# A change to a kernel

A Trainium2 kernel in raw Bass. Each change is traced through the code before it is run; then its result is given, and at the end why.

## The inputs

From the reference program:

~~~python
kernel_name = 'mk_hybrid_d1_jaxref_r4_a27b57'
~~~

The reference program's inputs, by name, type and shape:

~~~text
L0_attn_a_x: float32 [8, 512, 256]
L0_attn_a_Wq: float32 [256, 256]
L0_attn_a_Wkv: float32 [256, 256]
L0_attn_a_Wo: float32 [256, 256]
L0_attn_a_bo: float32 [256]
L0_attn_a_Wo0: float32 [256, 256]
L0_attn_a_bo0: float32 [256]
L0_attn_b_Wr: float32 [256, 256]
L0_attn_b_Wk: float32 [256, 256]
L0_attn_b_Wv: float32 [256, 256]
L0_attn_b_Wg: float32 [256, 256]
L0_attn_b_Wt: float32 [256, 256]
L0_attn_b_Wa: float32 [256, 256]
L0_attn_b_Wb: float32 [256, 256]
L0_attn_b_Wo: float32 [256, 256]
L0_attn_b_conv_w: float32 [256, 1, 4]
L0_attn_b_base_decay: float32 [256]
L0_attn_b_ln_weight: float32 [256]
L0_ffn_w_up: float32 [1024, 256]
L0_ffn_w_down: float32 [256, 1024]
~~~

## The kernel

This version passes the check below. Parts that the changes do not touch are left out, as marked.

~~~python
from contextlib import ExitStack
import numpy as np
import concourse.bass as bass
from concourse import mybir
F32 = mybir.dt.float32
F16 = mybir.dt.float16
BF16 = mybir.dt.bfloat16
ALU = mybir.AluOpType
ACT = mybir.ActivationFunctionType
AXX = mybir.AxisListType.X
B, L, D = 8, 512, 256
P = 128
H, HD = 16, 16
NT = L // P
# ... lines 15 to 22 left out
PIECE = WCH // 4
PIECES = 5
LN_EPS = 1e-5
STEPS = 8
RENORM = 4
CH = 64
NB = CH // STEPS
NCH = L // CH
# ... lines 31 to 45 left out
def build(nc, a_in, out):
    with ExitStack() as ctx:
# ... lines 48 to 54 left out
        ln_w = sb("ln_w", [P, D])
# ... lines 56 to 71 left out
        bank = [ctx.enter_context(nc.psum_tensor(f"bank{i}", [P, 512], F32)) for i in range(8)]
# ... lines 73 to 141 left out
        rs = sb("rs", [P, STEPS, HD], F32, late)
# ... lines 143 to 156 left out
        oss = sb("oss", [P, 3, B], F32, late)
        otmp = y[:, 1, :]
# ... lines 159 to 161 left out
        A = {n: sem("a_" + n) for n in (
            "bs ag ve sd rs xn xt xc pj rp zr v vs hiq lo qt qc kc s mx ex pt pce pco pv rd rx on ot oc op x1 x2").split()}
        F = {n: sem("f_" + n) for n in (
            "bs ag ve sd dn rs sc xn xt hi lo up g hh hl sq ss sm sr s1 s2 s3 dnm x").split()}
        C = {n: sem("c_" + n) for n in (
            "bs mc ag ve rs nm tz yn yt yc hal yd cv x1 pj ev tr rc").split()}
# ... lines 168 to 171 left out
        O = {n: sem("o_" + n) for n in "ov os t1 t1c gs gt gc pr sq ln sd dn rs t x".split()}
        Z = {n: sem("z_" + n) for n in "rs os t1 goa god gt gc pr sq rt dn iv".split()}
# ... lines 174 to 178 left out
        def turned_rows(pe, q, k):
# ... lines 180 to 185 left out
            last.then_inc(F["xt"], 1)
        def high_half(act, q, k):
            act.wait_ge(F["xt"], q * KD + 2 - k)
            if q >= 2:
                act.wait_ge(F["up"], (q - 1) * NF)
            act.activation(xh[:, q % 2, 0, k, :], bank[k][:, :], ACT.Copy).then_inc(F["hi"], 1)
# ... lines 192 to 197 left out
        def ffn_pe(pe, i):
            def up(q, n):
# ... lines 200 to 205 left out
                for part in range(2):
                    for k in range(KD):
                        last = pe.matmul(bank[2 + n % 2][:, :], wup[:, k, n * P:(n + 1) * P], xh[:, q % 2, part, k, :],
                                         start=(part == 0 and k == 0), stop=(part == 1 and k == KD - 1))
                last.then_inc(F["up"], 1)
            def down(t):
                q, e = divmod(t, NF)
                pe.wait_ge(F["hh"], t + 1)
                pe.wait_ge(F["hl"], t + 1)
                if e == 0 and q >= 2:
                    pe.wait_ge(F["x"], (q - 1) * NT)
                if e == 0 and q in (B, B + 1):
                    pe.wait_ge(O["t"], NT * B - 2 * (B + 1 - q))
                    pe.wait_ge(Z["sq"], B - 2 * (B + 1 - q))
                for u in range(NT):
                    for part in range(2):
                        last = pe.matmul(bank[4 + q % 2 * 2 + u // 2][:, u % 2 * D:u % 2 * D + D],
                                         hh[:, t % 2, part, u * P:(u + 1) * P], wdn[:, e, :],
                                         start=(e == 0 and part == 0 and u % 2 == 0), stop=(e == NF - 1 and part == 1),
# ... lines 225 to 248 left out
        def ffn_act(act, i):
# ... lines 250 to 252 left out
            for q in range(i * B, i * B + B):
                for n in range(NF):
# ... lines 255 to 258 left out
                    act.activation(h[:, t % 2, :], bank[2 + n % 2][:, :], ACT.Gelu, scale=1.0 / HI_X).then_inc(F["g"], 1)
# ... lines 260 to 263 left out
                    act.activation(hh[:, t % 2, 0, :], h[:, t % 2, :], ACT.Copy, scale=HI_H).then_inc(F["hh"], 1)
# ... lines 265 to 297 left out
        def ffn_dve(dve, i):
# ... lines 299 to 307 left out
            def add_rows(q, us):
                dve.wait_ge(F["dnm"], q * NF + NF)
                for u in us:
                    xt = x[:, tile(q, u), :]
# ... lines 312 to 397 left out
                    pool.tensor_tensor(tile_columns(1), tile_columns(0), inverse[:, :, 0], ALU.pow).then_inc(C["rs"], 1)
# ... lines 399 to 448 left out
        TURN = {1: 0, 0: 1, 2: 2, 3: 3}
        def convolved(n):
            return {0: 1, 1: 0, 2: 2, 4: 3}.get(n)
# ... lines 452 to 457 left out
        def beside(n):
            return (n // 2 + 1 if n % 2 == 0 and n < 2 * NT - 2 else None,
                    n + 1 if -1 <= n < NCH - 1 else None,
                    n - 1 if 1 <= n <= NCH else None,
                    (n - 3) // 2 if n % 2 == 1 and n >= 3 else None)
        NLC, NLW = 16 * 8, 16 * (6 + B)
        @block.tensor
        def _(pe):
# ... lines 466 to 598 left out
            def project(n, m, g):
# ... lines 600 to 607 left out
                for e in range(2):
                    for k in range(KD):
                        last = pe.matmul(bank[dst][:, e * PB * H:(e + 1) * PB * H],
                                         yT[:, (pc // 2) % 2, k, pc % 2, 4 * g + 2 * e:4 * g + 2 * e + 2, :
                                            ].rearrange("p w t -> p (w t)"),
                                         wcat[:, k, bass.ds(m * (PB * H), PB * H)],
                                         start=(k == 0), stop=(k == KD - 1), skip_group_check=True)
                last.then_inc(C["pj"], 1)
            def row_sums(it, half, oc_done):
                for e in range(2):
                    pe.wait_ge(T[e]["u"], it * STEPS)
                pe.wait_ge(S["rse"], it)
# ... lines 620 to 625 left out
            def turn_pairs(n, m):
                i = beside(n)[1] * NB + m
# ... lines 628 to 638 left out
            for m in range(B):
# ... lines 640 to 643 left out
                last.then_inc(C["yt"], 1)
            pe.wait_ge(C["yd"], B)
            for m in range(NB + 1):
                if m == 1:
                    pe.wait_ge(F["x"], B * NT)
                if m < NB:
# ... lines 650 to 654 left out
            for n in range(NCH):
                yt, pc, oc, ot = beside(n)
                cv = convolved(n)
                if yt is not None:
                    if yt >= 1:
                        pe.wait_ge(O["gc"], max(yt - 2, 0) * B)
                        pe.wait_ge(O["x"], max(yt - 2, 0) * B)
# ... lines 662 to 668 stand in the diff
                        project(n, m, 0)
                        if 0 <= n < NCH:
                            row_sums(n * NB + m, 1 - half, m + (n - 1) * NB if oc is not None else 0)
                        if yt is not None:
                            pe.wait_ge(C["yn"], yt * B + m + 1)
                            pe.wait_ge(C["yc"], TURN[yt] * B + m)
                            for k in range(KD):
                                last = pe.transpose(bank[5][:, k * P:(k + 1) * P], y[:, 0, k * P:(k + 1) * P], ident[:, :])
                            last.then_inc(C["yt"], 1)
                        if ot is not None:
                            pe.wait_ge(O["gs"], ot * B + m + 1)
                            pe.wait_ge(O["gc"], ot * B + m)
                            for k in range(KD):
                                last = pe.transpose(bank[5][:, k * P:(k + 1) * P], gos[:, k * P:(k + 1) * P], ident[:, :])
                            last.then_inc(O["gt"], 1)
                        project(n, m, 1)
                        if cv is not None:
# ... lines 686 to 692 stand in the diff
                                    last = pe.matmul(bank[6][:, k * P:(k + 1) * P],
                                                     rows[:, k, tap:tap + P],
                                                     dconv[:, tap, k, :], start=(tap == 0), stop=(tap == 3),
                                                     skip_group_check=True)
# ... lines 697 to 703 stand in the diff
                        if pc is not None:
                            turn_pairs(n, m)
                        if oc is not None:
                            pe.wait_ge(O["os"], oc * NB + m + 1)
                            pe.wait_ge(O["t1c"], oc * NB + m)
                            rows = (oc % 2) * CH
                            for e in range(2):
                                last = pe.matmul(bank[7][rows:rows + CH, e * P:(e + 1) * P], ovs[:, e, :], ident[:, :],
                                                 start=True, stop=True, skip_group_check=True)
# ... lines 713 to 719 stand in the diff
                    c = (m % 2 * 2 + e) * P
                    last = pe.matmul(bank[4 + m // 2][CH:2 * CH, c:c + P], ovs_all[:, 2 * m + e, :], ident[:, :],
                                     start=True, stop=True, skip_group_check=True)
# ... lines 723 to 727 left out
            for m in range(B + 1):
# ... lines 729 to 731 left out
                        last = pe.transpose(bank[2 + m % 2][:, k * P:(k + 1) * P], go[:, 1, m, k * P:(k + 1) * P], ident[:, :])
                    last.then_inc(Z["gt"], 1)
                if m >= 1:
# ... lines 735 to 741 stand in the diff
                    last.then_inc(Z["pr"], 1)
            ffn_pe(pe, 1)
        @block.scalar
        def _(act):
            def copy_rows(p, k):
                act.wait_ge(A["xt"], p * KD + k + 1)
                act.wait_ge(A["pj"], p * NT)
                act.activation(xnT[:, k, :], bank[3][:, :], ACT.Copy).then_inc(A["xc"], 1)
            def split_heads(p, par_p, u):
# ... lines 751 to 754 left out
                act.activation(V[:, par_p, u, :, 0:3 * HD].rearrange("p j (e d) -> p j e d", d=HD)[:, :, 0:3:2, :],
                               zr[:, u % 2, 1, :, :].rearrange("p (j e) d -> p j e d", e=2), ACT.Copy).then_inc(A["v"], 1)
                act.activation(qk4[:, u % 2, 0, :, 0:4:2, :],
                               zr[:, u % 2, 0, :, :].unsqueeze(2).to_broadcast([P, H, 2, HD]),
                               ACT.Copy).then_inc(A["hiq"], 1)
                act.activation(qk4[:, u % 2, 1, :, 0:2, :],
                               zr[:, u % 2, 1, :, :].unsqueeze(2).to_broadcast([P, H, 2, HD]),
                               ACT.Copy).then_inc(A["hiq"], 1)
            def copy_heads(p, par_p, u, w):
                act.wait_ge(A["qt"], p * (2 * NT) + 2 * u + w + 1)
                src = bank[0][:, :].bitcast(F16).rearrange("p (h t) -> p h t", t=P)
                if w == 0:
                    act.activation(qT[:, par_p, :, u * P:(u + 1) * P], src, ACT.Copy).then_inc(A["qc"], 1)
                else:
                    act.activation(kT[:, par_p, :, SEG + u * P:SEG + (u + 1) * P], src, ACT.Copy).then_inc(A["kc"], 1)
# ... lines 770 to 780 left out
            def copy_probs(b, t):
# ... lines 782 to 784 left out
                act.activation(probT[:, t % 2, :, :], bank[4 + t % 2][:, :].rearrange("p (i t) -> p i t", t=P),
                               ACT.Copy).then_inc(A["pco"], 1)
            def copy_norms(b, u):
                act.wait_ge(A["ot"], b * NT + u + 1)
                act.wait_ge(A["on"], b * NT + u)
                act.activation(rdT[:, :], bank[1][:, 0:D], ACT.Copy).then_inc(A["oc"], 1)
# ... lines 791 to 795 left out
            def batch(b, par_b, more, rows):
                nxt, par_n = b + 1, 1 - par_b
                for w in range(4, UB + 4):
# ... lines 799 to 809 left out
                    if (w - 5) % 3 == 0 and b * PIECES + (w - 5) // 3 < 4 * B:
                        c, piece = divmod(b * PIECES + (w - 5) // 3, 4)
                        part = lane[:, piece * PIECE:(piece + 1) * PIECE]
# ... lines 813 to 850 left out
            def normalise(n, m):
                yt = beside(n)[0]
# ... lines 853 to 855 left out
                act.activation(y[:, 0, :], x[:, bass.ds(m * NT + yt, 1), :].squeeze(1), ACT.Identity,
                               bias=ln_b[:, 2, bass.ds(m * NT + yt, 1)],
                               scale=ln_b[:, 1, bass.ds(m * NT + yt, 1)]).then_inc(C["yn"], 1)
            def evacuate_features(n, m):
                yt, _, _, ot = beside(n)
                if yt is not None:
                    slot = (m % 4) * 2 + m // 4
                    act.wait_ge(C["yt"], yt * B + m + 1)
                    act.wait_ge(C["cv"], TURN[yt] * B + m)
                    act.activation(yTs[:, :, 3:], bank[5][:, 0:D].rearrange("p (k t) -> p k t", t=P),
                                   ACT.Copy).then_inc(C["yc"], 1)
                    if yt >= 1:
                        act.activation(yTs[:, :, 0:3], yT[:, 1 - yt % 2, :, 1, bass.ds(slot, 1), CH - 3:].squeeze(2),
                                       ACT.Copy).then_inc(C["hal"], 1)
                    act.wait_ge(C["yc"], TURN[yt] * B + m + 1)
                    act.activation(yT[:, yt % 2, :, :, bass.ds(slot, 1), :].squeeze(3),
                                   yTs[:, :, 3:].rearrange("p k (s t) -> p k s t", t=CH), ACT.Copy).then_inc(C["yd"], 1)
                if convolved(n) == 0:
                    slot = (m % 4) * 2 + m // 4
                    act.wait_ge(C["cv"], TURN[0] * B + m)
                    act.activation(yTz[:, :, 3:].rearrange("p k (s t) -> p k s t", t=CH), yT[:, 0, :, :, slot, :],
                                   ACT.Copy).then_inc(C["yc"], 1)
                if ot is not None:
                    act.wait_ge(O["gt"], ot * B + m + 1)
                    act.wait_ge(O["pr"], ot * B + m)
                    act.activation(goT[:, :, :], bank[5][:, 0:D].rearrange("p (k t) -> p k t", t=P),
                                   ACT.Copy).then_inc(O["gc"], 1)
            def stage_outputs(n, m):
                oc = beside(n)[2]
                if oc is not None:
                    act.wait_ge(O["ov"], oc * NB + NB + 1)
                    act.wait_ge(O["t1"], oc * NB + m)
                    act.activation(ovs[:, :, :], ov[:, (oc % 2) * CH:(oc % 2) * CH + CH, bass.ds(m * 2, 2)].rearrange("p t e -> p e t"),
                                   ACT.Copy).then_inc(O["os"], 1)
            def stage_batch(n, m):
                ot = beside(n)[3]
                if ot is not None:
                    act.wait_ge(O["gt"], ot * B + m)
                    act.activation(gos[:, :], go[:, ot % 2, bass.ds(m, 1), :].squeeze(1), ACT.Copy).then_inc(O["gs"], 1)
            def evacuate_outputs(n, m):
                oc = beside(n)[2]
                if oc is None:
                    return
                act.wait_ge(O["t1"], oc * NB + m + 1)
                rows = (oc % 2) * CH
                act.activation(go[rows:rows + CH, (oc // 2) % 2, :, :].rearrange("p b (h i) -> p (b h) i", i=HD)[
                    :, :, bass.ds(m * 2, 2)].rearrange("p q i -> p i q"),
                    bank[7][rows:rows + CH, 0:2 * P].rearrange("p (i q) -> p i q", i=2), ACT.Copy).then_inc(O["t1c"], 1)
            def output_rms(n, m, part):
                ot = beside(n)[3]
                if ot is None:
                    return
                i = ot * B + m
                if part == 0:
                    act.wait_ge(O["pr"], i + 1)
                    act.wait_ge(O["dn"], i)
                    act.activation(osq, bank[6][:, 0:D].rearrange("p (k t) -> p k t", t=P), ACT.Square, accum_out=oss[:, 0, 0:1]).then_inc(O["sq"], 1)
                else:
                    act.wait_ge(O["sq"], i + 1)
# ... lines 915 to 920 stand in the diff
                act.activation(kkar[:, g, :, :], stg[:, half, g * RENORM:(g + 1) * RENORM, TKKA, :],
                               ACT.Copy).then_inc(S["ka"], 1)
            def stage_kv(half, row):
                act.activation(stg[:, half, :, TK:TV + 1, :].rearrange("p t q i -> p t (q i)"),
                               R[:, bass.ds(row, STEPS), QK * HD:(QV + 1) * HD], ACT.Copy).then_inc(G["kv"], 1)
            def retention(part, k, row):
                if part == 0:
                    act.wait_ge(G["e2"], k)
                    act.activation(wtmp[:, :, :], R[:, bass.ds(row, STEPS), QW * HD:(QW + 1) * HD], ACT.Exp).then_inc(G["e1"], 1)
                else:
                    act.wait_ge(G["wd"], k + 1)
                    act.activation(wtmp[:, :, :], wtmp[:, :, :], ACT.Exp, scale=-1.0).then_inc(G["e2"], 1)
            def gates(part, k, row):
                if part == 0:
                    act.wait_ge(G["g2"], k)
                    act.activation(ge[:, :, :], R[:, bass.ds(row, STEPS), QR * HD:], ACT.Exp, scale=-1.0).then_inc(G["g1"], 1)
# ... lines 937 to 945 left out
            def factors(k, half):
                act.wait_ge(G["f2"], k + 1)
                act.wait_ge(O["ov"], k)
                act.activation(fac[:, :, :], gf[:, half, :, :], ACT.Exp, scale=-1.0).then_inc(G["fc"], 1)
            def row_sums(k):
                act.wait_ge(S["rsum"], k + 1)
                act.wait_ge(O["ov"], k)
                act.activation(rs[:, :, :], rsum.rearrange("p (t i) -> p t i", i=HD), ACT.Copy).then_inc(S["rse"], 1)
            def root(t1):
                for e in range(2):
                    act.wait_ge(T[e]["pn"], t1)
                act.activation(lnr.rearrange("p (e i) -> p e i", e=2), pn[:, :, 1, :], ACT.Ln, scale=1.0 / HD).then_inc(S["ln"], 1)
                act.wait_ge(S["ln"], t1)
                act.activation(rt, lnr, ACT.Exp, scale=0.5).then_inc(S["rt"], 1)
            def normalise_first(m):
                act.wait_ge(C["yt"], max(m - 1, 0))
                act.activation(y[:, m % 2, :], x[:, m * NT, :], ACT.Identity, bias=ln_b[:, 2, m * NT:m * NT + 1],
                               scale=ln_b[:, 1, m * NT:m * NT + 1]).then_inc(C["yn"], 1)
            def features_first(m):
                act.wait_ge(C["yt"], m + 1)
                act.activation(yT[:, 0, :, :, (m % 4) * 2 + m // 4, :],
                               bank[3 + m % 3][:, 0:D].rearrange("p (k s t) -> p k s t", k=KD, t=CH), ACT.Copy).then_inc(C["yd"], 1)
# ... lines 968 to 985 left out
            for n in range(NCH):
                yt, pc, oc, ot = beside(n)
                if n == 0:
                    act.wait_ge(C["rc"], NB * 2)
# ... lines 990 to 995 left out
                if yt is not None and yt >= 1:
                    act.wait_ge(C["yd"], yt * B)
                    act.wait_ge(C["hal"], max(yt - 2, 0) * B)
                    act.wait_ge(C["pj"], max(yt - 1, 0) * 4 * NB)
                if oc is not None:
                    act.wait_ge(O["gs"], max(oc // 2 - 1, 0) * B)
                for pair in range(NB // 2):
                    for half in range(2):
                        m = pair * 2 + half
                        t0 = n * CH + m * STEPS
                        it = n * NB + m
                        row_it = n % 2 * CH + m * STEPS
                        row_next = (n % 2 * CH + m * STEPS + STEPS) % (2 * CH)
                        for j in range(STEPS):
# ... lines 1010 to 1012 left out
                            if j == 0:
                                if m >= 1:
                                    evacuate_outputs(n, m - 1)
                                elif n >= 1:
                                    evacuate_outputs(n - 1, NB - 1)
                                normalise(n, m)
                                if m == 0 and ot is not None:
                                    act.wait_ge(O["t1c"], (2 * ot + 2) * NB)
                                stage_batch(n, m)
                            if j == 1:
                                gates(0, it, row_it)
                                stage_kv(1 - half, row_next)
                                retention(1, it + 1, row_next)
                            if j == 2:
                                evacuate_projection(n, m, 0)
                            if j == 3:
                                factors(it, 1 - half)
                                evacuate_features(n, m)
                            if j == 4:
                                row_sums(it)
                                evacuate_projection(n, m, 1)
# ... lines 1034 to 1044 stand in the diff
                            if j == 0:
                                if n + 1 < NCH:
                                    act.wait_ge(C["rc"], (n + 1) * NB * 2 - 2 + 2 * m)
                                else:
                                    act.wait_ge(C["rc"], NCH * NB * 2)
                                act.wait_ge(G["wc"], it + 1)
                                retention(0, it + 1, row_next)
                            if j == 4:
                                gates(1, it, row_it)
                            if t1 < L and (j + 1) % RENORM == 1:
                                beside_sums(t1 + 1)
                                act.wait_ge(S["sg"], t1)
                                act.wait_ge(G["f2"], it + (j + 1) // RENORM)
                                log_norms(0 if j + 1 > RENORM else 1)
                            if t1 < L and (j + 1) % RENORM == 2:
# ... lines 1060 to 1063 left out
                                act.wait_ge(G["ka"], it + 1 + g)
# ... lines 1065 to 1072 left out
            evacuate_outputs(NCH - 1, NB - 1)
            act.wait_ge(O["ov"], L // STEPS + 1)
            for part in range(2):
                i8 = slice(part * HD // 2, (part + 1) * HD // 2)
                act.activation(ovs_all[:, i8, :], ov[:, CH:2 * CH, i8].rearrange("p t i -> p i t"), ACT.Copy).then_inc(Z["os"], 1)
            act.preload_act_table_set("gelu_and_others")
            for c in (0, 2):
                act.wait_ge(Z["t1"], 2 * c + 2)
                act.activation(four_rows(c), four_sums(c), ACT.Copy).then_inc(Z["goa"], 1)
            for k in (1, 0):
                high_half(act, B, k)
            for m in range(B + 1):
                if m < B:
                    act.wait_ge(Z["gt"], m + 1)
                    act.wait_ge(Z["pr"], max(m - 1, 0))
                    act.activation(goT_pair[m % 2], bank[2 + m % 2][:, 0:D].rearrange("p (k t) -> p k t", t=P),
                                   ACT.Copy).then_inc(Z["gc"], 1)
                if m >= 1:
                    act.wait_ge(Z["pr"], m)
                    act.wait_ge(Z["sq"], max(m - 2, 0))
                    act.activation((osq, y[:, 0, :].rearrange("p (k t) -> p k t", t=P))[m % 2], bank[4 + (m - 1) % 4][:, 0:D].rearrange("p (k t) -> p k t", t=P), ACT.Square,
                                   accum_out=oss[:, 0, m - 1:m]).then_inc(Z["sq"], 1)
            ffn_act(act, 1)
        @block.vector
        def _(dve):
# ... lines 1098 to 1176 left out
            def add_residual(b, n0, u):
                dve.wait_ge(A["op"], b * NT + u + 1)
                xt = x[:, bass.ds(n0 + u, 1), :].squeeze(1)
                dve.tensor_tensor(xt, xt, bank[1][:, D:2 * D], ALU.add).then_inc(A["x1"], 1)
                dve.wait_ge(A["x1"], b * NT + u + 1)
                dve.tensor_tensor(xt, xt, bias_a[:, min(u, 1), :], ALU.add).then_inc(A["x2"], 1)
            def scan_lanes(s):
# ... lines 1184 to 1191 left out
                part = lane[:, piece * PIECE:(piece + 1) * PIECE]
# ... lines 1193 to 1292 left out
            dve.tensor_scalar(other_columns(ln_b[:, 0, :]), other_columns(mean_b[:, :, 1]), LN_EPS, None, ALU.add).then_inc(C["ve"], 1)
# ... lines 1294 to 1298 left out
            dve.memset(rs[:, :, :], 0.0).then_inc(ini, 1)
            dve.memset(R[:, 2 * CH - STEPS:, :], 0.0).then_inc(ini, 1)
            dve.memset(ov[:, 2 * CH - STEPS:, :], 0.0).then_inc(ini, 1)
            dve.memset(yTs[:, :, 0:3], 0.0).then_inc(ini, 1)
            dve.memset(yTz[:, :, 0:3], 0.0).then_inc(ini, 1)
            dve.wait_ge(C["rs"], 2)
# ... lines 1305 to 1317 stand in the diff
                    return
# ... lines 1319 to 1337 stand in the diff
                        m = pair * 2 + half
                        t0 = n * CH + m * STEPS
                        it = n * NB + m
                        for j in range(STEPS):
                            jj, g = j % RENORM, j // RENORM
                            t1 = t0 + (j + 1)
                            if jj == 0:
                                dve.wait_ge(S["kk"], it * 2 + (g + 1))
                                dve.wait_ge(S["ka"], it * 2 + (g + 1))
                            for e in range(2):
                                dve.wait_ge(T[e]["u"], t0 + j)
                                dve.tensor_tensor(ij(xs[:, e, 0, :]), ij(rows8(U[:, half if j else 1 - half, (j - 1) % STEPS, :], e)),
                                                  row(kkr[:, jj, :], i=HD // 2), ALU.mult).then_inc(T[e]["x"], 1)
                            for e in range(2):
                                dve.wait_ge(T[e]["x"], t1)
                                dve.wait_ge(T[e]["sq"], t0 + j)
                                dve.tensor_reduce(pn[:, e, :, :].rearrange("p a i -> p (a i)"),
                                                  xs[:, e, :, :].rearrange("p a (i j) -> p (a i) j", j=HD), AXX,
                                                  ALU.add).then_inc(T[e]["pn"], 1)
                            if jj == 1:
                                dve.wait_ge(G["ls"], it * 2 + (g + 1))
                            if jj == 2:
                                dve.wait_ge(S["ka"], it * 2 + (g + 2))
                            if jj == 3:
                                dve.wait_ge(S["kk"], it * 2 + (g + 2))
                            for e in range(2):
                                dve.wait_ge(T[e]["pn"], t1)
# ... lines 1365 to 1374 stand in the diff
                                    dve.wait_ge(S["wu"], t1)
                                dve.tensor_tensor(rows8(zz, e), rows8(wu, e), rows8(zz, e), ALU.subtract).then_inc(T[e]["d"], 1)
                                if e == 1:
                                    continue
                                dve.wait_ge(S["rt"], t1)
                                if jj == 0:
                                    dve.tensor_scalar(sring[:, 3, :], rt, LN_EPS, None, ALU.add).then_inc(S["sg"], 1)
                                else:
                                    dve.scalar_tensor_tensor(sring[:, jj - 1, :], sring[:, (jj + 2) % RENORM, :], LN_EPS, rt,
                                                             ALU.mult, ALU.add).then_inc(S["sg"], 1)
                            if j == 6:
                                add_output(n, m, 1)
# ... lines 1387 to 1394 stand in the diff
                                if jj == RENORM - 1:
                                    dve.wait_ge(T[e]["d"], t1)
                                    dve.tensor_tensor(ij(rows8(zz, e)), ij(rows8(zz, e)), col(lam[:, 8 * e:8 * e + 8], HD // 2),
                                                      ALU.mult).then_inc(T[e]["k"], 1)
                                else:
                                    dve.tensor_tensor(ij(rows8(kv, e)), col(sring[:, (jj + 3) % RENORM, 8 * e:8 * e + 8], HD // 2),
                                                      ij(rows8(kv0[:, j % 2, :], e)), ALU.mult).then_inc(T[e]["k"], 1)
                            new = kv0[:, j % 2, :] if jj == RENORM - 1 else kv
                            if j == 0:
                                dve.wait_ge(S["rsum"], it)
                            for e in range(2):
                                dve.wait_ge(T[e]["d"], t1)
                                dve.wait_ge(T[e]["k"], t1)
                                dve.tensor_tensor(rows8(U[:, half, j, :], e), rows8(zz, e), rows8(new, e),
                                                  ALU.add).then_inc(T[e]["u"], 1)
            dve.wait_ge(S["rt"], L)
            for e in range(2):
                dve.wait_ge(T[e]["sq"], L)
                dve.tensor_reduce(pn[:, e, 1, :], ij(xs[:, e, 1, :]), AXX, ALU.add).then_inc(T[e]["pn"], 1)
            dve.wait_ge(O["ov"], L // STEPS)
            def last_row_sums(t):
                dve.tensor_reduce(rs[:, t:t + 4, :].rearrange("p t i -> p (t i)"),
                                  U[:, 1, t:t + 4, :].rearrange("p t (i j) -> p (t i) j", j=HD), AXX, ALU.add).then_inc(Z["rs"], 1)
            for e in range(2):
                dve.wait_ge(T[e]["u"], L)
            last_row_sums(0)
# ... lines 1421 to 1426 stand in the diff
            rows_normalised(dve, B, range(NT))
            dve.wait_ge(O["gs"], (NT - 1) * B)
            for c in (1, 3):
# ... lines 1430 to 1435 left out
            for pair in range(B // 2):
                two = slice(2 * pair, 2 * pair + 2)
                dve.wait_ge(Z["rt"], pair + 1)
                dve.tensor_scalar(oss[:, 2, two], oss[:, 1, two], D ** -0.5, 1e-6, ALU.mult, ALU.add).then_inc(Z["dn"], 1)
                dve.wait_ge(Z["dn"], pair + 1)
                dve.reciprocal(oss[:, 2, two], oss[:, 2, two]).then_inc(Z["iv"], 1)
                dve.wait_ge(Z["iv"], pair + 1)
                for m in (2 * pair, 2 * pair + 1):
                    i = (NT - 1) * B + m
# ... lines 1445 to 1451 stand in the diff
        @block.gpsimd
        def _(pool):
# ... lines 1454 to 1462 left out
            pool.tensor_tensor(other_columns(ln_b[:, 1, :]), other_columns(ln_b[:, 0, :]), inverse[:, :, :], ALU.pow).then_inc(C["rs"], 1)
            def retention_add(k):
                pool.wait_ge(G["e1"], k + 1)
                pool.tensor_tensor(wtmp[:, :, :], wtmp[:, :, :], decay[:, :].unsqueeze(1).to_broadcast([P, STEPS, HD]),
                                   ALU.add).then_inc(G["wd"], 1)
            def retention_clip(k, half):
                pool.tensor_scalar(stg[:, half, :, TW, :], wtmp[:, :, :], 0.01, 0.99, ALU.max, ALU.min).then_inc(G["wc"], 1)
            def a_times_kk(k, half, row):
                pool.wait_ge(S["ka"], max(2 * k - 2, 0))
                pool.tensor_tensor(stg[:, half, :, TKKA, :], R[:, bass.ds(row, STEPS), QKKA * HD:(QKKA + 1) * HD],
                                   R[:, bass.ds(row, STEPS), QKK * HD:(QKK + 1) * HD], ALU.mult).then_inc(G["ka"], 1)
            def outer_product(half, j):
                pool.tensor_tensor(ij(kv0[:, j % 2, :]), col(stg[:, half, j, TK, :]), row(stg[:, half, j, TV, :]),
                                   ALU.mult).then_inc(S["k0"], 1)
            def gate_clamp(k):
                pool.tensor_scalar(ge[:, :, :], ge[:, :, :], E_MAX, None, ALU.min).then_inc(G["gm"], 1)
            def gate_sum(k, half):
                pool.wait_ge(G["g2"], k + 1)
                pool.wait_ge(G["fc"], k)
                pool.tensor_tensor(gf[:, half, :, :], gl[:, :, 0:HD], gl[:, :, HD:], ALU.add).then_inc(G["f1"], 1)
            def norm_sum(k, half):
                pool.wait_ge(G["ls"], 2 * k + 1)
                pool.wait_ge(G["f1"], k)
                pool.tensor_tensor(gf[:, half, :, :], gf[:, half, :, :], ls[:, :, :], ALU.add).then_inc(G["f2"], 1)
            def outputs(k, row):
                pool.wait_ge(G["fc"], k + 1)
                if k < L // STEPS:
                    pool.wait_ge(S["rse"], k + 1)
# ... lines 1491 to 1496 stand in the diff
            retention_add(0)
            pool.wait_ge(G["e2"], 1)
# ... lines 1499 to 1501 left out
            for n in range(NCH):
                if n >= 2:
                    pool.wait_ge(O["os"], (n - 1) * NB)
                for pair in range(NB // 2):
                    for half in range(2):
                        m = pair * 2 + half
                        t0 = n * CH + m * STEPS
                        it = n * NB + m
                        row_next = (n % 2 * CH + m * STEPS + STEPS) % (2 * CH)
                        row_last = (n % 2 * CH + m * STEPS + (2 * CH - STEPS)) % (2 * CH)
                        for j in range(STEPS):
                            if j == 0:
                                pool.wait_ge(G["wc"], it + 1)
                            for e in range(2):
                                pool.wait_ge(T[e]["u"], t0 + j)
                            pool.tensor_tensor(ij(wu[:, :]), ij(U[:, half if j else 1 - half, (j - 1) % STEPS, :]),
                                               col(stg[:, half, j, TW, :]), ALU.mult).then_inc(S["wu"], 1)
                            if j == 3:
                                pool.wait_ge(G["g1"], it + 1)
                            if j == 6:
                                pool.wait_ge(G["e2"], it + 2)
                            if j < STEPS - 1:
                                outer_product(half, j + 1)
                            else:
                                pool.wait_ge(G["kv"], it + 2)
# ... lines 1527 to 1532 stand in the diff
                                else:
                                    pool.wait_ge(C["rc"], NCH * NB * 2)
                                a_times_kk(it + 1, 1 - half, row_next)
                            if j == 2:
                                norm_sum(it, 1 - half)
                            if j == 3:
                                gate_clamp(it)
                            if j == 5:
                                outputs(it, row_last)
# ... lines 1542 to 1547 stand in the diff
            row_roots(pool, B + 1)
            for pair in range(B // 2):
                two = slice(2 * pair, 2 * pair + 2)
                pool.wait_ge(Z["sq"], 2 * pair + 2)
                pool.tensor_tensor(oss[:, 1, two], oss[:, 0, two], halves[:, 0, 0:2], ALU.pow).then_inc(Z["rt"], 1)
            ffn_pool(pool, 1)
def constants():
# ... lines 1555 to 1566 left out
    for w, scale in enumerate((HD ** -0.5, 1.0)):
        t[:, 0, w, :] = np.concatenate([cos, cos], -1) * scale
        t[:, 1, w, :] = np.concatenate([-sin, sin], -1) * scale
    t = t.reshape(NT, P, 2, 2, HD).transpose(1, 0, 2, 3, 4)
    return {"c_ident": eye, "c_mask": m, "c_rope": np.ascontiguousarray(t.astype(np.float32))}
def layout(inputs):
    g = {k: np.asarray(v) for k, v in inputs.items()}
    a, b, f = "L0_attn_a_", "L0_attn_b_", "L0_ffn_"
    cat = np.concatenate([g[b + n].T.reshape(D, H, HD).transpose(0, 2, 1).reshape(D, D)
                          for n in ("Wb", "Wt", "Wa", "Wk", "Wv", "Wr", "Wg")], axis=1)
    return {
        "x": g[a + "x"], "wqkv": np.concatenate([g[a + "Wq"], g[a + "Wkv"]], axis=1),
        "wo_a": np.stack([g[a + "Wo0"], g[a + "Wo"]]), "bo": g[a + "bo"], "bo0": g[a + "bo0"],
        "wcat": cat, "wo_b": g[b + "Wo"].T, "conv_w": g[b + "conv_w"].reshape(D, 4),
# ... lines 1581 to 1584 left out
def kernel(**inputs):
# ... lines 1586 to 1593 left out
    out = nc.dram_tensor("out_x", (B, L, D), F32, kind="ExternalOutput").ap()
# ... lines 1595 to 1597 left out
~~~

## The check

Each version is built for the chip and then run in the instruction-level simulator with its race detector on. The run must end, and the outputs must be finite and agree with the reference within bounds. A version can fail by a data race, a semaphore race, a deadlock, NaN or inf, wrong values, a read of memory that it has not written, or a refusal by the build. The simulator fills memory that was never written with NaN and refuses most reads of bytes that still belong to an earlier tile.

## Change 1, to the kernel above

~~~diff
--- before.py
+++ after.py
@@ -662,7 +662,7 @@
                 if pc is not None:
                     pe.wait_ge(C["yd"], (pc // 2 + 1) * B)
                 if ot is not None:
-                    pe.wait_ge(C["x1"], min(ot + 3, NT) * B)
+                    pe.wait_ge(C["x1"], min(ot + 3, NT) * B * 2)
                 for pair in range(NB // 2):
                     for half in range(2):
                         m = pair * 2 + half
@@ -686,7 +686,7 @@
                             pe.wait_ge(C["yc"], TURN[cv] * B + m + 1)
                             if cv >= 1:
                                 pe.wait_ge(C["hal"], (cv - 1) * B + m + 1)
-                            pe.wait_ge(C["x1"], TURN[cv] * B + m)
+                            pe.wait_ge(C["x1"], max((TURN[cv] * B + m) * 2 - 1, 0))
                             rows = yTs if cv >= 1 else yTz
                             for k in range(KD):
                                 for tap in range(4):
@@ -697,7 +697,7 @@
                             last.then_inc(C["cv"], 1)
                         if ot is not None:
                             pe.wait_ge(O["gc"], ot * B + m + 1)
-                            pe.wait_ge(O["t"], ot * B + m)
+                            pe.wait_ge(O["t"], max((ot * B + m) * 2 - 1, 0))
                             for k in range(KD):
                                 last = pe.matmul(bank[6][:, 0:D], goT[:, k, :], wo_b[:, k, :], start=(k == 0), stop=(k == KD - 1))
                             last.then_inc(O["pr"], 1)
@@ -713,7 +713,7 @@
                             last.then_inc(O["t1"], 1)
             pe.wait_ge(O["t1c"], (NCH - 1) * NB)
             pe.wait_ge(S["rse"], L // STEPS)
-            pe.wait_ge(O["t"], (NT - 1) * B)
+            pe.wait_ge(O["t"], (NT - 1) * B * 2)
             for m in range(NB):
                 pe.wait_ge(Z["os"], m // 4 + 1)
                 for e in range(2):
@@ -735,7 +735,7 @@
                     pe.wait_ge(Z["gc"], m)
                     if m >= 5:
                         pe.wait_ge(Z["sq"], m - 4)
-                        pe.wait_ge(O["t"], (NT - 1) * B + m - 4)
+                        pe.wait_ge(O["t"], (NT - 1) * B * 2 + m - 4)
                     for k in range(KD):
                         last = pe.matmul(bank[4 + (m - 1) % 4][:, 0:D], goT_pair[(m - 1) % 2][:, k, :], wo_b[:, k, :],
                                          start=(k == 0), stop=(k == KD - 1))
@@ -915,6 +915,21 @@
                     act.activation(oss[:, 1, 0:1], oss[:, 0, 0:1], ACT.Ln, scale=1.0 / D).then_inc(O["ln"], 1)
                     act.wait_ge(O["ln"], i + 1)
                     act.activation(oss[:, 1, 0:1], oss[:, 1, 0:1], ACT.Exp, scale=0.5).then_inc(O["sd"], 1)
+            def evacuate_convolution(n, m):
+                yt = convolved(n)
+                if yt is None:
+                    return
+                act.wait_ge(C["cv"], TURN[yt] * B + m + 1)
+                act.wait_ge(C["x1"], (TURN[yt] * B + m) * 2)
+                act.activation(otmp, bank[6][:, 0:D], ACT.Copy).then_inc(C["x1"], 1)
+            def scale_outputs(n, m):
+                ot = beside(n)[3]
+                if ot is None:
+                    return
+                i = ot * B + m
+                act.wait_ge(O["rs"], i + 1)
+                act.wait_ge(O["x"], i)
+                act.activation(otmp, bank[6][:, 0:D], ACT.Copy, scale=oss[:, 2, 0:1]).then_inc(O["t"], 1)
             def copy_kk(row):
                 act.activation(kkr, R[:, bass.ds(row, RENORM), QKK * HD:(QKK + 1) * HD], ACT.Copy).then_inc(S["kk"], 1)
             def copy_kka(half, g):
@@ -1034,11 +1049,13 @@
                             if j == 5:
                                 output_rms(n, m, 0)
                                 output_rms(n, m, 1)
+                                evacuate_convolution(n, m)
                             if j == 6:
                                 stage_outputs(n, m)
                                 evacuate_pairs(n, m, 0)
                             if j == 7:
                                 evacuate_pairs(n, m, 1)
+                                scale_outputs(n, m)
                             for e in range(2):
                                 act.wait_ge(T[e]["u"], t1)
                                 act.activation(xs[:, e, 1, :], rows8(U[:, half, j, :], e), ACT.Square).then_inc(T[e]["sq"], 1)
@@ -1305,13 +1322,6 @@
             dve.scalar_tensor_tensor(other_columns(ln_b[:, 2, :]), other_columns(mean_b[:, :, 0]), -1.0, other_columns(ln_b[:, 1, :]),
                                      ALU.mult, ALU.mult).then_inc(C["nm"], 1)
             dve.wait_ge(ini, NINI)
-            def add_convolution(n, m):
-                yt = convolved(n)
-                if yt is None:
-                    return
-                dve.wait_ge(C["cv"], TURN[yt] * B + m + 1)
-                xt = x[:, bass.ds(m * NT + yt, 1), :].squeeze(1)
-                dve.tensor_tensor(xt, xt, bank[6][:, 0:D], ALU.add).then_inc(C["x1"], 1)
             def add_output(n, m, part):
                 ot = beside(n)[3]
                 if ot is None:
@@ -1319,19 +1329,11 @@
                 i = ot * B + m
                 if part == 0:
                     dve.wait_ge(O["sd"], i + 1)
+                    dve.wait_ge(O["t"], max(2 * i - 1, 0))
                     dve.tensor_scalar(oss[:, 2, 0:1], oss[:, 1, 0:1], 1e-6, None, ALU.add).then_inc(O["dn"], 1)
-                elif part == 1:
+                else:
                     dve.wait_ge(O["dn"], i + 1)
                     dve.reciprocal(oss[:, 2, 0:1], oss[:, 2, 0:1]).then_inc(O["rs"], 1)
-                elif part == 2:
-                    dve.wait_ge(O["rs"], i + 1)
-                    dve.wait_ge(O["x"], i)
-                    dve.scalar_tensor_tensor(otmp, bank[6][:, 0:D], oss[:, 2, 0:1], ln_w[:, :],
-                                             ALU.mult, ALU.mult).then_inc(O["t"], 1)
-                else:
-                    dve.wait_ge(O["t"], i + 1)
-                    xt = x[:, bass.ds(m * NT + ot, 1), :].squeeze(1)
-                    dve.tensor_tensor(xt, xt, otmp, ALU.add).then_inc(O["x"], 1)
             for n in range(NCH):
                 for pair in range(NB // 2):
                     for half in range(2):
@@ -1365,10 +1367,7 @@
                                 dve.tensor_tensor(ij(rows8(zz, e)), col(pn[:, e, 0, :], HD // 2),
                                                   row(kkar[:, g, jj, :], i=HD // 2), ALU.mult).then_inc(T[e]["z"], 1)
                             if j == 6:
-                                add_convolution(n, m)
                                 add_output(n, m, 0)
-                            if j == 7:
-                                add_output(n, m, 2)
                             for e in range(2):
                                 dve.wait_ge(T[e]["z"], t1)
                                 if e == 0:
@@ -1387,8 +1386,6 @@
                             dve.wait_ge(S["sg"], t1)
                             if jj == RENORM - 1:
                                 dve.reciprocal(lam, sring[:, jj - 1, :]).then_inc(S["lam"], 1)
-                                if j == 7:
-                                    add_output(n, m, 3)
                                 dve.wait_ge(S["lam"], it * 2 + (g + 1))
                             dve.wait_ge(S["k0"], t1)
                             for e in range(2):
@@ -1421,6 +1418,7 @@
             dve.wait_ge(S["rt"], L + 1)
             dve.tensor_scalar(sring[:, 3, :], rt, LN_EPS, None, ALU.add).then_inc(S["sg"], 1)
             last_row_sums(4)
+            dve.wait_ge(O["x"], (NT - 1) * B)
             row_stats(dve, B)
             row_moments(dve, B)
             row_scales(dve, B)
@@ -1445,7 +1443,7 @@
                     dve.wait_ge(O["x"], i)
                     dve.scalar_tensor_tensor(otmp, bank[4 + m % 4][:, 0:D], oss[:, 2, m:m + 1], ln_w[:, :],
                                              ALU.mult, ALU.mult).then_inc(O["t"], 1)
-                    dve.wait_ge(O["t"], i + 1)
+                    dve.wait_ge(O["t"], (NT - 1) * B * 2 + m + 1)
                     xt = x[:, m * NT + NT - 1, :]
                     dve.tensor_tensor(xt, xt, otmp, ALU.add).then_inc(O["x"], 1)
             ffn_dve(dve, 1)
@@ -1491,6 +1489,26 @@
                 else:
                     pool.wait_ge(Z["rs"], 2)
                 pool.tensor_tensor(ov[:, bass.ds(row, STEPS), :], rs[:, :, :], fac[:, :, :], ALU.mult).then_inc(O["ov"], 1)
+            def add_convolution(n, m):
+                yt = convolved(n)
+                if yt is None:
+                    return
+                pool.wait_ge(C["x1"], (TURN[yt] * B + m) * 2 + 1)
+                xt = x[:, m * NT + yt, :]
+                pool.tensor_tensor(xt, xt, otmp, ALU.add).then_inc(C["x1"], 1)
+            def weigh_output(n, m):
+                ot = beside(n)[3]
+                if ot is None:
+                    return
+                pool.wait_ge(O["t"], (ot * B + m) * 2 + 1)
+                pool.tensor_tensor(otmp, otmp, ln_w[:, :], ALU.mult).then_inc(O["t"], 1)
+            def add_output(n, m):
+                ot = beside(n)[3]
+                if ot is None:
+                    return
+                pool.wait_ge(O["t"], (ot * B + m) * 2 + 2)
+                xt = x[:, m * NT + ot, :]
+                pool.tensor_tensor(xt, xt, otmp, ALU.add).then_inc(O["x"], 1)
             pool.wait_ge(ini, NINI)
             pool.wait_ge(C["rc"], NB * 2)
             a_times_kk(0, 0, 0)
@@ -1527,6 +1545,12 @@
                                 outer_product(1 - half, 0)
                             if j == 0:
                                 retention_add(it + 1)
+                                if it >= 1:
+                                    weigh_output((it - 1) // NB, (it - 1) % NB)
+                            if j == 4 and it >= 1:
+                                add_output((it - 1) // NB, (it - 1) % NB)
+                            if j == 7:
+                                add_convolution(n, m)
                             if j == 1:
                                 if n + 1 < NCH:
                                     pool.wait_ge(C["rc"], (n + 1) * NB * 2 - 2 + 2 * m)
@@ -1542,6 +1566,8 @@
                                 gate_sum(it, half)
                             if j == 6:
                                 retention_clip(it + 1, 1 - half)
+            weigh_output(NCH - 1, NB - 1)
+            add_output(NCH - 1, NB - 1)
             norm_sum(L // STEPS, 1)
             outputs(L // STEPS, L % (2 * CH) + 2 * CH - STEPS)
             row_roots(pool, B)
~~~

### Trace

1. Hunks in order.
- PE, n loop: the `C["x1"]` threshold for `ot` is doubled; the convolution wait becomes `2k-1`; the `O["t"]` wait before the projection into bank 6 becomes `2i-1`.
- PE, tail: two `O["t"]` thresholds are rebased to `(NT-1)*B*2`.
- ACT: new `evacuate_convolution` (bank 6 to `otmp`, first `C["x1"]`) at j=5, and `scale_outputs` (bank 6 times `oss[:, 2, 0:1]` to `otmp`, first `O["t"]`) at j=7.
- DVE: `add_convolution` and parts 2 and 3 of `add_output` go; part 0 gains an `O["t"]` wait; the tail gains an `O["x"]` wait and a rebased `O["t"]` wait.
- Pool: new `add_convolution` at j=7, `weigh_output` one iteration late at j=0, `add_output` one iteration late at j=4, with a final pair after the loop.

2. Operand legality. Pool's new instructions touch `x`, `otmp` (a slice of `y`) and `ln_w`, all SBUF. Of the new instructions only ACT's read bank 6, and the Trainium skill (PSUM) allows that while denying PSUM to GpSimd. The ACT scale is a [P,1] pointer. Legal.

3. Convolution counts. The order is n=0 (yt 1, TURN 0), n=1 (yt 0, TURN 1), n=2 (TURN 2), n=4 (TURN 3). For sequence number k, ACT waits 2k and makes 2k+1; Pool waits 2k+1 and makes 2k+2. PE waits 2k-1 before it overwrites bank 6, which is the copy of k-1. At k=0 this is 0; at k=1 it is 1; at k=31 it is 61. At n=3 PE wants 3*8*2 = 48, reached by Pool's j=7 of n=2, m=7. Does that instruction need PE's n=3? At that point Pool needs `T[e]["u"]` at t0+7 and `G["kv"]`, which ACT supplies at j=1. It needs nothing from n=3. Closed by `if j == 7: add_convolution(n, m)` lying inside n=2.

4. Output counts. For i = ot*8+m: ACT makes 2i+1 after `O["x"] >= i`, Pool makes 2i+2 after seeing 2i+1, then adds and raises `O["x"]` to i+1. PE waits 2i-1, the previous copy out of bank 6. DVE part 0 also waits 2i-1, so `oss[:, 2, 0:1]` is not rewritten before ACT has used it. ACT's j=7 wait `O["x"] >= i` within an `ot` chunk needs Pool's j=4 of the same iteration, which is earlier in time. Consistent; the two incrementing engines alternate under waits.

5. Does `otmp` serve both users at once? Convolutions run at n=0,1,2,4 and outputs at n=3,5,7. The seam is n=3 to n=4: `add_output(3, 7)` now runs at it=32, j=4, while ACT's first convolution copy of n=4 comes at j=5 with no `O["x"]` wait of its own. What could order them is PE: at n=4, yt = 4//2+1 = 3, and PE waits
`pe.wait_ge(O["x"], max(yt - 2, 0) * B)`, which is 8, before any work of n=4. The copy waits `C["cv"] >= 25`, which PE makes after that wait. The read of `otmp` therefore precedes the overwrite, so no race is shown here. That same wait now deserves its own trace.

6. Who makes `O["x"]` reach 8? The eighth increment belongs to i=7, chunk n=3, m=7. Previously DVE made it at j=7 of it=31, within n=3. Now it is made by
`if j == 4 and it >= 1: add_output((it - 1) // NB, (it - 1) % NB)`, with (31//8, 31%8) = (3, 7), so at it=32, j=4, which is already n=4, m=0. PE stands at the head of n=4 until Pool gets there.

7. What does Pool need to get to j=4 of it=32? Take t0 = 256.
- j=0: `G["wc"] >= 33`, made by Pool's own clip at it=31; `T[e]["u"] >= 256`.
- j=1: `C["rc"] >= 5*16-2+0 = 78`. Pairs for chunk 4 were turned by PE in n=3, up to 80, so this closes.
- j=2: `norm_sum(32)` wants `G["ls"] >= 65`, consistent with ACT's call at j=0.
- j=3: `G["g1"] >= 33`, from ACT's j=1.
- j=4: `pool.wait_ge(T[e]["u"], t0 + j)` = 260, for both e.
The 260th `u` is DVE's step j=3. That step has `dve.wait_ge(T[e]["sq"], t0 + j)` = 259 before its reduce, and `u` follows through the pn/z/d chain.

8. The 259th `sq` is ACT's Square at j=2 of it=32. In ACT's program order it follows
`if j == 2: evacuate_projection(n, m, 0)` with n=4, m=0. The data of that evacuation is `project(4, 0, 0)`: at n=4, pc = 5, so a projection exists. PE issues it inside the pair/half loop of n=4 and signals `last.then_inc(C["pj"], 1)`. That is after PE's `O["x"] >= 8`.
The body of `evacuate_projection` is left out. Its arguments equal those of PE's `project(n, m, 0)`, and a copy of that result has to wait for the matmul that makes it.

9. Is there a way round the loop? Could the projection have been issued ahead? The loop calls `project(n, m, 0)` with the current n and m, and the lead-in before it serves chunk n=-1. The PE wait stands before `for pair in range(NB // 2)`, so no part of n=4 on PE escapes it. Could ACT issue Square first? ACT is strict FIFO, per the Trainium skill (TensorE page, queue depths), and the Square stands later in the text. Could Pool add earlier? `add_output` is under j == 4 and Pool's queue is in order. No way round is printed.

10. The cycle: PE at n=4 waits for `O["x"]` = 8, from Pool at j=4; Pool waits for `u` = 260, from DVE j=3; DVE waits for `sq` = 259, from ACT j=2; ACT waits for the projection of n=4, m=0, from PE. Nothing else increments any of these in between. The other output chunks escape: PE's only `yt >= 1` trips are n=0, n=2 and n=4, and the thresholds at n=0 and n=2 are 0.

11. Remaining places. In the tail Pool's last `add_output` brings `O["x"]` to 24 before `norm_sum`, and DVE's new wait comes after `last_row_sums(4)`, so Pool's `Z["rs"] >= 2` is met. PE's tail wait 48 is met by the last `weigh_output`. `O["t"]` in the DVE tail counts 48+m+1 by ones. These hold.

12. Weighing. The counts and `otmp` sharing hold, and no earlier fault shows in n=0 to 3. The delayed `O["x"]` closes a wait cycle at the start of n=4 on every schedule. The one unseen link is the body of `evacuate_projection`. The forecast is a hang.

Verdict before the run: it deadlocks (chance of passing: 6 in 100).

### Result

The version deadlocked.

~~~text
DeadlockException: Deadlock detected!
simulate(): machine quiescent with 6 timeline(s) still parked — deadlock:
  Core 0: PE waits for PL, PL waits for DVE, DVE waits for ACT, ACT waits for PE.
  The program has branches, so an instruction said to be still to come may never run.
  Core 0: PE is stuck at I-7960 (EventSemaphore, just before kernel.py:610): o_x (Sem242) is 7 and must be >= 8. PL I-45326 (TensorTensor, kernel.py:1511) would add 1, but comes 3 instructions after I-45322, where PL is stuck; 24 more instructions would add to it.
  Core 0: PL is stuck at I-45322 (EventSemaphore, just before kernel.py:1535): t0_u (Sem201) is 259 and must be >= 260. DVE I-34261 (TensorTensor, kernel.py:1405) would add 1, but comes 15 instructions after I-34235, where DVE is stuck; 252 more instructions would add to it.
  Core 0: DVE is stuck at I-34235 (TensorReduce, kernel.py:1356): t0_sq (Sem203) is 258 and must be >= 259. ACT I-17694 (Activation, kernel.py:1061) would add 1, but comes 3 instructions after I-17690, where ACT is stuck; 253 more instructions would add to it.
  Core 0: ACT is stuck at I-17690 (EventSemaphore, just before kernel.py:838): c_pj (Sem187) is 80 and must be >= 81. PE I-7964 (Matmult, kernel.py:610) would add 1, but comes 4 instructions after I-7960, where PE is stuck; 47 more instructions would add to it.
  Core 0: SP is stuck at I-117 (DMACopy, kernel.py:446): f_x (Sem172) is 32 and must be >= 36. DVE I-43000 (TensorScalarPtr, kernel.py:312) would add 1, but comes 5322 instructions after I-34235, where DVE is stuck; 31 more instructions would add to it.
~~~

## Trying a fix

Steps 6 to 10 found this cycle: `o_x` is 7 of 8 for PE, `t0_u` 259 of 260 for PL, `t0_sq` 258 of 259 for DVE, and `c_pj` 80 of 81 for ACT. The repair must keep two orders separately. PE needs only the bank 6 copy, `O["t"]` 15; ACT needs `O["x"]` 8 before reusing `otmp`. A recounting slip also stands in `down`: `O["t"]` now ends at 56, not 32.

~~~diff
--- before.py
+++ after.py
@@ -216,5 +216,5 @@
                     pe.wait_ge(F["x"], (q - 1) * NT)
                 if e == 0 and q in (B, B + 1):
-                    pe.wait_ge(O["t"], NT * B - 2 * (B + 1 - q))
+                    pe.wait_ge(O["t"], (2 * NT - 1) * B - 2 * (B + 1 - q))
                     pe.wait_ge(Z["sq"], B - 2 * (B + 1 - q))
                 for u in range(NT):
@@ -659,5 +659,5 @@
                     if yt >= 1:
                         pe.wait_ge(O["gc"], max(yt - 2, 0) * B)
-                        pe.wait_ge(O["x"], max(yt - 2, 0) * B)
+                        pe.wait_ge(O["t"], max((yt - 2) * B * 2 - 1, 0))
                 if pc is not None:
                     pe.wait_ge(C["yd"], (pc // 2 + 1) * B)
@@ -922,4 +922,5 @@
                 act.wait_ge(C["cv"], TURN[yt] * B + m + 1)
                 act.wait_ge(C["x1"], (TURN[yt] * B + m) * 2)
+                act.wait_ge(O["x"], max(yt - 2, 0) * B)
                 act.activation(otmp, bank[6][:, 0:D], ACT.Copy).then_inc(C["x1"], 1)
             def scale_outputs(n, m):
~~~

ACT makes `O["t"]` 15 at j=7 of n=3, so PE enters n=4 without needing Pool's late add. ACT's new wait at j=5 is met by Pool's j=4, which needs no later ACT step. In `down`, 54 and 56 again mean the last readers of the banks. Left-out lines may hold other stale counts of `C["x1"]` or `O["t"]`; that is the main remaining risk. Chance of passing: 85 in 100.

The patched version passed the check.

The passing run confirms that the cycle at n=4 is gone, though the patched version was not run on a chip. The patch cures the fault: both new waits stand for real hand-overs, of bank 6 and of `otmp`, and no part of the change is given up. The threshold in `down` was corrected in the same run, so no run tested that hunk alone. Left-out waits were not read.

## Why change 1 failed

A wait must not stand ahead of work that its own increment needs. The rule comes from the code and the message. Before the change DVE made the deciding `O["x"]` increment at j=7 of chunk 3, which needs nothing that PE issues in chunk 4. The waits are the program's own semaphores, so a chip would hang too.

A second rule covers `down`: a threshold stands for particular increments, so it must be recounted when others are added before them.

The trace in hindsight. Steps 6 to 10 decided it. Step 8's left-out `evacuate_projection` body was inferred; the message confirms that ACT waits there on `C["pj"]`.

One claim in step 12 is false as to the counts, while its forecast of a hang and its word on `otmp` stand: "The counts and `otmp` sharing hold". One `O["t"]` count was left behind: `pe.wait_ge(O["t"], NT * B - 2 * (B + 1 - q))` in `down` asks 30 and 32 for q=8 and 9. The outputs of the chunks, with Pool's pair after its loop, now bring it to 48 and the tail to 56, so these waits no longer cover the tail's bank reads; for these waits to cover them, 54 and 56 are needed. No step examined it. The patched version corrects it with `(2 * NT - 1) * B`. Whether the low thresholds race was not shown by a run: the failing version hangs first, and the patched one no longer has them.

To carry over. When a semaphore's increment moves to another engine and a later iteration, trace each old waiter to see whether that iteration needs work queued behind the wait. When the number of increments per trip changes, recount each threshold on that semaphore, including those in functions the diff does not touch.
